# A change to a kernel

A Trainium2 kernel in Tile for eight cores. Each change is traced through the code before it is run; then its result is given, and at the end why.

## The inputs

From the reference program:

~~~python
kernel_name = 'mk_xattn_ffn_d1_seqx_r8_f5a9f1'
~~~

The reference program's inputs, by name, type and shape, before any split over the cores:

~~~text
x: bfloat16 [16, 256, 128]
ctx_1024: bfloat16 [16, 64, 128]
L0_xattn_Wk: bfloat16 [128, 128]
L0_xattn_Wv: bfloat16 [128, 128]
L0_xattn_bv: bfloat16 [128]
L0_xattn_Wq: bfloat16 [128, 128]
L0_xattn_bq: bfloat16 [128]
L0_xattn_Wo: bfloat16 [128, 128]
L0_xattn_bo: bfloat16 [128]
L0_ffn_Wr: bfloat16 [128, 8]
L0_ffn_br: bfloat16 [8]
L0_ffn_W1: bfloat16 [8, 128, 512]
L0_ffn_b1: bfloat16 [8, 512]
L0_ffn_g1: bfloat16 [8, 512]
L0_ffn_be1: bfloat16 [8, 512]
L0_ffn_W2: bfloat16 [8, 512, 128]
L0_ffn_b2: bfloat16 [8, 128]
L0_ffn_g2: bfloat16 [8, 128]
L0_ffn_be2: bfloat16 [8, 128]
~~~

## The kernel

This version passes the check below.

~~~python
import ml_dtypes
import numpy as np
from concourse import mybir
from concourse.libnrt import (
    PhysicalAddress,
    get_dma_mask_from_physical,
    logical_to_physical_core_id,
)
BF = mybir.dt.bfloat16
F16 = mybir.dt.float16
F32 = mybir.dt.float32
U32 = mybir.dt.uint32
AF = mybir.ActivationFunctionType
ALU = mybir.AluOpType
AX = mybir.AxisListType
ET = mybir.EngineType
EPS = 1e-5
CHIP = ("core_a", "core_b", "hbm")
def input_shard_spec():
    return {"x": (CHIP, None, None), "ctx_1024": (CHIP, None, None)}
def _route(arm, src_rank, dst_rank):
    base = arm.logical - arm.logical % 8
    s = logical_to_physical_core_id(base + src_rank, arm.node_id_4, trn_type="TRN2")
    d = logical_to_physical_core_id(base + dst_rank, arm.node_id_4, trn_type="TRN2")
    return PhysicalAddress.from_phys(d, node_id=arm.node_id_4), get_dma_mask_from_physical(s, d)
def kernel(tc, ins, outs):
    nc = tc.nc
    pe, act, dve, pool, sp = nc.tensor, nc.scalar, nc.vector, nc.gpsimd, nc.sync
    W = {k: ins["L0_ffn_" + k] for k in ("Wr", "br", "W1", "b1", "g1", "be1", "W2", "b2", "g2", "be2")}
    A = {k: ins["L0_xattn_" + k] for k in ("Wk", "Wv", "bv", "Wq", "bq", "Wo", "bo")}
    blob = np.zeros((128, 128 * 3 + 12 + 512), np.float32)
    eye = np.eye(128, dtype=np.float32)
    blob[:, 0:128] = eye
    blob[:, 128:256] = eye
    blob[127, 128:256] = -1.0
    blob[:, 255] = 0.0
    blob[0, 256 + 127] = 1.0
    for j in range(4):
        blob[j, 384 + j] = 1.0
        blob[j, 388 + j] = -1.0
        blob[4 + j, 388 + j] = 1.0
        blob[j, 396 + 128 * j:524 + 128 * j] = 1.0
    cdram = nc.inline_tensor(blob.astype(ml_dtypes.bfloat16), name="consts_bf")
    sb_cm = tc.sbuf_pool(name="sb", bufs=1)
    wk_cm = tc.sbuf_pool(name="wk", bufs=2)
    ps_cm = tc.psum_pool(name="ps", bufs=1)
    with sb_cm as sb, wk_cm as wk, ps_cm as ps:
        def T(shape, dt, name):
            return sb.tile(shape, dt, name=name)
        def PS(tag, shape, dt, name):
            return ps.tile(shape, dt, name=name, tag=tag, bufs={"z": 3, "h": 2, "a": 1, "s": 1, "m": 1}[tag])
        C = T([128, 908], BF, "C")
        IB = C[:, 0:128]
        X = T([128, 2, 2, 128], BF, "X")
        CTX = T([128, 128], BF, "CTX")
        WK, WQ, WV, WO = (T([128, 128], BF, n) for n in ("WK", "WQ", "WV", "WO"))
        W1 = T([128, 8, 512], BF, "W1")
        W2 = T([128, 8, 4, 128], BF, "W2")
        W1p = T([128, 8, 512], BF, "W1p")
        W2p = T([128, 8, 4, 128], BF, "W2p")
        GBR = T([16, 512], BF, "GBR")
        BQ = T([128, 2], BF, "BQ")
        BO = T([1, 128], BF, "BO")
        BR = T([1, 8], BF, "BR")
        WR = T([128, 8], BF, "WR")
        G2R = T([8, 128], BF, "G2R")
        FR = T([128, 2, 128], BF, "FR")
        B2R = T([8, 2, 128], BF, "B2R")
        ones = T([128, 128], BF, "ones")
        dve.memset(ones[:], 1.0)
        junk = T([128, 512], BF, "junk")
        dve.memset(junk[:], 0.0)
        IH = T([128, 128], F16, "IH")
        sp.dma_start(out=X[:], in_=ins["x"][:, :, :].rearrange("b (p a) d -> p b a d", a=2))
        act.dma_start(out=WQ[:], in_=A["Wq"][:, :])
        sp.dma_start(out=C[:, 0:396], in_=cdram[:, 0:396])
        act.dma_start(out=WK[:], in_=A["Wk"][:, :])
        act.preload_act_table_set("natural_log_exp_and_others")
        sp.dma_start(out=CTX[:], in_=ins["ctx_1024"][:, :, :].rearrange("b c d -> (b c) d"))
        sp.dma_start(out=WO[:], in_=A["Wo"][:, :])
        sp.dma_start(out=WV[:], in_=A["Wv"][:, :])
        pool.dma_start(out=BQ[:, 0:1], in_=A["bq"][:].rearrange("(p o) -> p o", o=1))
        pool.dma_start(out=BO[:], in_=A["bo"][:].rearrange("(o p) -> o p", o=1))
        pool.dma_start(out=BQ[:, 1:2], in_=A["bv"][:].rearrange("(p o) -> p o", o=1))
        pool.dma_start(out=GBR[0:8, :], in_=W["g1"][:, :])
        pool.dma_start(out=GBR[8:16, :], in_=W["be1"][:, :])
        pool.dma_start(out=W1p[127:128, :, :], in_=W["b1"][:, :].rearrange("(o e) f -> o e f", o=1))
        for e in range(0, 8, 2):
            sp.dma_start(out=W1[:, e:e + 2, :], in_=W["W1"][e:e + 2, :, :].rearrange("e d f -> d e f"))
            if e == 2:
                sp.dma_start(out=W2[:, 0:2], in_=W["W2"][0:2, :, :].rearrange("e (f c) d -> f e c d", c=4))
        for e in range(2, 8, 2):
            sp.dma_start(out=W2[:, e:e + 2], in_=W["W2"][e:e + 2, :, :].rearrange("e (f c) d -> f e c d", c=4))
        pool.dma_start(out=WR[:], in_=W["Wr"][:, :])
        pool.dma_start(out=BR[:], in_=W["br"][:].rearrange("(o p) -> o p", o=1))
        pool.memset(B2R[:], 0.0)
        pool.dma_start(out=C[:, 396:908], in_=cdram[:, 396:908])
        pool.memset(FR[:], 0.0)
        pool.dma_start(out=B2R[4:8], in_=W["b2"][:, :].rearrange("(g j) d -> j g d", g=2))
        pool.dma_start(out=G2R[:], in_=W["g2"][:, :])
        pool.dma_start(out=FR[4:8], in_=W["g2"][:, :].rearrange("(g j) d -> j g d", g=2))
        pool.dma_start(out=FR[8:12], in_=W["be2"][:, :].rearrange("(g j) d -> j g d", g=2))
        G2B = T([128, 2, 4, 128], BF, "G2B")
        FB = T([128, 2, 128], BF, "FB")
        pool.memset(G2B[:], 0.0)
        pool.memset(FB[:], 0.0)
        for j in range(4):
            sp.dma_start(out=G2B[4 + j:5 + j, :, j, :], in_=W["g2"][:, :].rearrange("(g j) d -> j g d", g=2)[j:j + 1])
        sp.dma_start(out=FB[8:12], in_=W["be2"][:, :].rearrange("(g j) d -> j g d", g=2))
        iota = T([128, 8], F32, "iota")
        pool.iota(iota[:], pattern=[[1, 8]], base=0, channel_multiplier=0, allow_small_or_imprecise_dtypes=True)
        eps1 = T([128, 1], F32, "eps1")
        dve.memset(eps1[:], EPS)
        one1 = T([128, 1], F32, "one1")
        dve.memset(one1[:], 1.0)
        xaT = T([128, 2, 256], F16, "xaT")
        dve.memset(xaT[:], 1.0)
        xnT = T([128, 4, 128], F16, "xnT")
        dve.memset(xnT[:], 1.0)
        VO = T([128, 2, 2, 128], F16, "VO")
        dve.memset(VO[:], 0.0)
        O512 = T([128, 32], BF, "O512")
        dve.memset(O512[:], 1.0 / 512)
        O128 = T([128, 32], BF, "O128")
        dve.memset(O128[:], 1.0 / 128)
        ONEH = T([1, 128], F16, "ONEH")
        dve.memset(ONEH[:], 1.0)
        jp = PS("z", [128, 512], F32, "jp")
        def warm(n, w=512, jp=jp):
            for _ in range(n):
                pe.matmul(jp[:, 0:w], lhsT=junk[:, 0:128], rhs=junk[:, 0:w], start=True, stop=True)
        XA = T([128, 4, 128], F16, "XA")
        XN = T([128, 4, 128], F16, "XN")
        st1 = T([128, 4, 6], F32, "st1")
        mv1 = T([128, 4, 2], F32, "mv1")
        lv1 = T([128, 4], F32, "lv1")
        rs1 = T([128, 4], F32, "rs1")
        P = T([128, 2, 2, 64], F16, "P")
        psm = T([128, 4], F32, "psm")
        nmx = T([128, 4], F32, "nmx")
        rinv = T([128, 4], F32, "rinv")
        PT = T([128, 2, 128], F16, "PT")
        X2 = T([128, 4, 128], F32, "X2")
        st2 = T([128, 4, 6], F32, "st2")
        mv2 = T([128, 4, 2], F32, "mv2")
        lv2s = T([128, 4], F32, "lv2s")
        rs2 = T([128, 4], F32, "rs2")
        def bn(b, src, st):
            for a in range(2):
                dve.bn_stats(st[:, 2 * b + a, :], src(2 * b + a))
        def ag(b, st, mv):
            for i in (2 * b, 2 * b + 1):
                dve.bn_aggr(mv[:, i, :], st[:, i, :])
        def rstd(b, mv, lv, rs):
            r = slice(2 * b, 2 * b + 2)
            act.activation(lv[:, r], mv[:, r, 1], AF.Ln, bias=eps1[:, 0:1])
            act.activation(rs[:, r], lv[:, r], AF.Exp, scale=-0.5)
        def norm(b, out, src, mv, rs):
            for i in (2 * b, 2 * b + 1):
                dve.tensor_scalar(out[:, i, :], src(i), mv[:, i, 0:1], rs[:, i:i + 1], op0=ALU.subtract, op1=ALU.mult)
        def turn(b, src, dst, tag="h"):
            tp = PS(tag, [128, 2, 128], F16, "tp")
            for a in range(2):
                pe.transpose(tp[:, a, :], src[:, 2 * b + a, :], IH[:])
            return lambda: act.copy(dst, tp[0:127, :, :])
        xs = lambda i: X[:, i // 2, i % 2, :]
        x2s = lambda i: X2[:, i, :]
        W1P = {}
        def prep_w1(e, tag="z"):
            w1_p = PS(tag, [128, 512], F32, "w1_p")
            pe.matmul(w1_p[:], lhsT=C[:, 128:256], rhs=W1[:, e, :], start=True, stop=True)
            return lambda eng=act.copy: eng(W1p[0:127, e, :], w1_p[0:127, :])
        GB = T([128, 8, 4, 2], BF, "GB")
        def prep_gb():
            gb_p = PS("m", [128, 4, 16], BF, "gb_p")
            for c in range(4):
                pe.transpose(gb_p[:, c, :], GBR[:, c::4], IB[0:16, 0:16])
            dve.tensor_copy(GB[:].rearrange("p e c s -> p c s e"), gb_p[:].rearrange("p c (s e) -> p c s e", s=2))
        def prep_w2(e):
            pool.tensor_tensor(W2p[:, e], W2[:, e], GB[:, e, :, 0:1].broadcast_to([128, 4, 128]), op=ALU.mult)
        CDB = T([128, 2, 4, 128], BF, "CDB")
        MSP = [T([128, 2, 128], BF, f"MSP{k}") for k in range(2)]
        MK = T([8, 4], F32, "MK")
        CDc = T([128, 2, 2, 4], BF, "CDc")
        def rows_a():
            cd_p = PS("a", [128, 2, 4, 2], F32, "cd_p")
            for e in range(8):
                for c in range(4):
                    pe.matmul(cd_p[:, e // 4, e % 4, :], lhsT=W2[:, e, c, :], rhs=GB[:, e, c, :], start=c == 0, stop=c == 3)
            act.copy(CDc[:].rearrange("p g s j -> p g j s"), cd_p[:])
        CDR = T([8, 2, 128], BF, "CDR")
        def rows_c():
            cdr_p = PS("a", [8, 2, 128], BF, "cdr_p")
            for g in range(2):
                pe.transpose(cdr_p[:, g, :], CDc[:, g].rearrange("p s j -> p (s j)"), IB)
            dve.tensor_tensor(CDR[:], cdr_p[:], B2R[:], op=ALU.add)
            for j in range(4):
                dve.tensor_scalar(CDB[0:8, :, j, :], CDR[:], MK[:, j:j + 1], None, op0=ALU.mult)
        G2T = T([128, 8], F32, "G2T")
        DG = T([128, 8, 128], BF, "DG")
        def prep_g2t():
            g2_p = PS("s", [128, 8], BF, "g2_p")
            pe.transpose(g2_p[:], G2R[:], IB[0:8, 0:8])
            dve.tensor_copy(G2T[:], g2_p[:])
        def prep_dg(e):
            pool.tensor_scalar(DG[:, e, :], IB, G2T[:, e:e + 1], None, op0=ALU.mult)
        WRp = T([128, 8], F16, "WRp")
        def prep_wr():
            wr_p = PS("s", [128, 8], F32, "wr_p")
            pe.matmul(wr_p[:], lhsT=C[:, 128:256], rhs=WR[:], start=True, stop=False)
            pe.matmul(wr_p[:], lhsT=C[0:1, 256:384], rhs=BR[0:1, :], start=False, stop=True)
            dve.tensor_copy(WRp[:], wr_p[:])
        LG = T([128, 4, 8], F32, "LG")
        mx8 = T([128, 4, 8], F32, "mx8")
        ix8 = T([128, 4, 8], U32, "ix8")
        ixf = T([128, 4, 2], F32, "ixf")
        dl = T([128, 4], F32, "dl")
        ex = T([128, 4], F32, "ex")
        gk = T([128, 4, 2], F32, "gk")
        exq = T([128, 4], F32, "exq")
        geq = T([128, 4, 2, 8], F32, "geq")
        gate = T([128, 4, 8], F32, "gate")
        CM = T([128, 2, 2, 2, 128], BF, "CM")
        gte = T([128, 4, 2, 8], F32, "gte")
        def router(part):
            if part == 0:
                lg_p = PS("m", [128, 4, 8], F32, "lg_p")
                for i in range(4):
                    pe.matmul(lg_p[:, i, :], lhsT=xnT[:, i, :], rhs=WRp[:], start=True, stop=True)
                dve.tensor_copy(LG[:], lg_p[:])
            elif part == 1:
                for i in range(4):
                    dve.max(mx8[:, i, :], LG[:, i, :])
                for i in range(4):
                    dve.max_index(ix8[:, i, :], mx8[:, i, :], LG[:, i, :])
                dve.tensor_tensor(dl[:], mx8[:, :, 1], mx8[:, :, 0], op=ALU.subtract)
                dve.tensor_copy(ixf[:], ix8[:, :, 0:2])
            elif part == 2:
                act.activation(ex[:], dl[:], AF.Exp)
                act.activation(exq[:], ex[:], AF.Ln, bias=one1[:, 0:1])
                act.activation(gk[:, :, 0], exq[:], AF.Exp, scale=-1.0)
                dve.tensor_tensor(geq[:], iota[:].rearrange("p (a k e) -> p a k e", a=1, k=1).broadcast_to([128, 4, 2, 8]), ixf[:].rearrange("p a (k e) -> p a k e", e=1).broadcast_to([128, 4, 2, 8]), op=ALU.is_equal)
                pool.tensor_tensor(gk[:, :, 1], gk[:, :, 0], ex[:], op=ALU.mult)
                pool.tensor_tensor(gte[:], geq[:], gk[:].rearrange("p a (k e) -> p a k e", e=1).broadcast_to([128, 4, 2, 8]), op=ALU.mult)
                pool.tensor_tensor(gate[:], gte[:, :, 0, :], gte[:, :, 1, :], op=ALU.add)
            else:
                for g in range(2):
                    pool.tensor_copy(CM[:, :, g, :, 8:12], gate[:, :, 4 * g:4 * g + 4].rearrange("p (b a) e -> p b a e", b=2))
        OUT = [T([128, 2, 128], BF, f"OUT{b}") for b in range(2)]
        RCV = [T([128, 7, 256], BF, f"RCV{b}") for b in range(2)]
        H, HQ, Z, ST, ACC, WW, WWQ, VEE, R1, R2, S2, MSB, PR, GC = ({} for _ in range(14))
        def mm1(i, hc):
            b, e = i // 8, i % 8
            xr = xnT[:, 2 * b:2 * b + 2, :].rearrange("p a t -> p (a t)")
            if hc == 0:
                H[i] = wk.tile([128, 4, 256], BF, name="H", bufs=4)
                HQ[i] = wk.tile([128, 4, 256], BF, name="HQ", bufs=4)
            hp = PS("h", [128, 2, 256], F32, "hp")
            for k in range(2):
                pe.matmul(hp[:, k, :], lhsT=W1p[:, e, 2 * hc + k::4], rhs=xr, start=True, stop=True)
            act.activation(H[i][:, 2 * hc:2 * hc + 2, :], hp[:], AF.Relu)
        def sq(i, hc):
            hs = slice(2 * hc, 2 * hc + 2)
            eng = pool if hc == 0 and 3 <= i < 15 else dve
            eng.tensor_tensor(HQ[i][:, hs, :], H[i][:, hs, :], H[i][:, hs, :], op=ALU.mult)
        HS, HQS = {}, {}
        def pair(i):
            HS[i] = wk.tile([128, 2, 256], BF, name="HS", bufs=3)
            dve.tensor_tensor(HS[i][:], H[i][:, 0:2, :], H[i][:, 2:4, :], op=ALU.add)
        def pairq(i):
            HQS[i] = wk.tile([128, 2, 256], BF, name="HQS", bufs=3)
            dve.tensor_tensor(HQS[i][:], HQ[i][:, 0:2, :], HQ[i][:, 2:4, :], op=ALU.add)
        def mm2(i):
            g, j, e = i // 4, i % 4, i % 8
            if j % 2 == 0:
                Z[g, j // 2] = PS("z", [128, 2, 256], F32, "zt")
            z = Z[g, j // 2]
            for c in range(4):
                pe.matmul(z[:, j % 2, :], lhsT=W2p[:, e, c, :], rhs=H[i][:, c, :], start=c == 0 and j % 2 == 0, stop=False)
        def stat(i):
            g, j = i // 4, i % 4
            if j == 0:
                ST[g] = PS("s", [128, 2, 2, 4, 32], F32, "st")
            n = 2 if i in HS else 4
            for s, src in ((0, HS.get(i, H[i])), (1, HQS.get(i, HQ[i]))):
                for t in range(2):
                    for c in range(n):
                        pe.matmul(ST[g][:, t, s, j, :], lhsT=src[:, c, 128 * t:128 * t + 128], rhs=O512[:], start=c == 0, stop=c == n - 1)
        def s1a(g, fill=()):
            fill = list(fill)
            st = ST[g][:, :, :, :, 0]
            MSB[g] = MSP[g % 2]
            msq = wk.tile([128, 2, 4], F32, name="msq")
            ve = wk.tile([128, 2, 4], F32, name="ve")
            lv = wk.tile([128, 2, 4], F32, name="lv")
            VEE[g] = wk.tile([128, 2, 4], F32, name="vee")
            m = wk.tile([128, 2, 4], F32, name="m")
            dve.tensor_copy(m[:], st[:, :, 0, :])
            if fill:
                fill.pop(0)()
            dve.tensor_tensor(msq[:], m[:], m[:], op=ALU.mult)
            if fill:
                fill.pop(0)()
            dve.scalar_tensor_tensor(ve[:], st[:, :, 1, :], EPS, msq[:], op0=ALU.add, op1=ALU.subtract)
            dve.tensor_scalar(ve[:], ve[:], EPS, None, op0=ALU.max)
            S1[g] = m, ve, lv
        S1 = {}
        def s1c(g):
            m, ve, lv = S1[g]
            act.activation(lv[:], ve[:], AF.Ln)
            act.activation(MSB[g][:, :, 4:8], lv[:], AF.Exp, scale=0.5)
            dve.tensor_copy(MSB[g][:, :, 0:4], m[:])
            dve.tensor_scalar(VEE[g][:], ve[:], EPS, None, op0=ALU.mult)
        def s1b(g):
            r1_p = PS("m", [128, 2, 128], BF, "r1_p")
            for t in range(2):
                pe.transpose(r1_p[:, t, :], MSB[g][:, t, :], IB)
            R1[g] = wk.tile([128, 256], BF, name="R1")
            dve.tensor_copy(R1[g][:], r1_p[:].rearrange("p t d -> p (t d)"))
        def s2u(g, k):
            for j in (2 * k, 2 * k + 1):
                pe.matmul(Z[g, k][:, j % 2, :], lhsT=CDB[:, g % 2, j, :], rhs=R1[g][:], start=False, stop=j % 2 == 1)
        def s2a(g, k, e1=act, e2=dve):
            if k == 0:
                WW[g] = wk.tile([128, 4, 256], BF, name="WW")
                WWQ[g] = wk.tile([128, 4, 256], BF, name="WWQ")
            ks = slice(2 * k, 2 * k + 2)
            if e1 is act:
                act.activation(WW[g][:, ks, :], Z[g, k][:], AF.Relu)
            else:
                dve.tensor_scalar(WW[g][:, ks, :], Z[g, k][:], 0.0, None, op0=ALU.max)
            if e2 is act:
                act.activation(WWQ[g][:, ks, :], WW[g][:, ks, :], AF.Square)
            else:
                e2.tensor_tensor(WWQ[g][:, ks, :], WW[g][:, ks, :], WW[g][:, ks, :], op=ALU.mult)
        def s2b(g):
            S2[g] = PS("m", [128, 2, 2, 4, 32], F32, "s2")
            for j in range(4):
                for s, src in ((0, WW[g]), (1, WWQ[g])):
                    for t in range(2):
                        pe.matmul(S2[g][:, t, s, j, :], lhsT=src[:, j, 128 * t:128 * t + 128], rhs=O128[:], start=True, stop=True)
        LV2, MU2 = {}, {}
        def s2c(g):
            s2 = S2[g][:, :, :, :, 0]
            msq2 = wk.tile([128, 2, 4], F32, name="msq2")
            v2 = wk.tile([128, 2, 4], F32, name="v2")
            LV2[g] = wk.tile([128, 2, 4], F32, name="lv2")
            MU2[g] = wk.tile([128, 2, 4], F32, name="mu2")
            if g >= 2:
                dve.tensor_scalar(CM[:, 1, g % 2, :, 4:8], s2[:, :, 0, :], -1.0, None, op0=ALU.mult)
            dve.tensor_copy(MU2[g][:], s2[:, :, 0, :])
            dve.tensor_tensor(msq2[:], MU2[g][:], MU2[g][:], op=ALU.mult)
            dve.tensor_tensor(v2[:], s2[:, :, 1, :], msq2[:], op=ALU.subtract)
            dve.scalar_tensor_tensor(v2[:], v2[:], 0.0, VEE[g][:], op0=ALU.max, op1=ALU.add)
            V2[g] = v2
        V2 = {}
        CMF = {g: T([128, 2, 4], F32, f"CMF{g}") for g in (2, 3)}
        def s2l(g):
            act.activation(LV2[g][:], V2[g][:], AF.Ln)
            act.activation(LV2[g][:], LV2[g][:], AF.Exp, scale=-0.5)
        def s2d(g):
            b, gg = g // 2, g % 2
            cm = CM[:, b, gg]
            gsl = gate[:, 2 * b:2 * b + 2, 4 * gg:4 * gg + 4]
            if g >= 2:
                dve.tensor_tensor(CMF[g][:], LV2[g][:], gsl, op=ALU.mult)
                return
            return [lambda: dve.tensor_tensor(cm[:, :, 0:4], LV2[g][:], gsl, op=ALU.mult),
                    lambda: dve.scalar_tensor_tensor(cm[:, :, 4:8], cm[:, :, 0:4], -1.0, MU2[g][:], op0=ALU.mult, op1=ALU.mult)]
        R2G = T([128, 256], BF, "R2G")
        def gate_rows():
            rg_p = PS("m", [128, 2, 128], BF, "rg_p")
            for t in range(2):
                pe.transpose(rg_p[:, t, :], CM[:, 1, 1, t, :], IB)
            act.copy(R2G[:], rg_p[:].rearrange("p t d -> p (t d)"))
        def s2e(g, eng=dve.tensor_copy, tag="m"):
            r2_p = PS(tag, [128, 2, 128], BF, "r2_p")
            for t in range(2):
                pe.transpose(r2_p[:, t, :], CM[:, g // 2, g % 2, t, :], IB)
            R2[g] = wk.tile([128, 256], BF, name="R2")
            eng(R2[g][:], r2_p[:].rearrange("p t d -> p (t d)"))
        BCF = {}
        def s2f(g):
            BCF[g] = wk.tile([128, 4, 256], BF, name="BCF")
            row = tc.dram_tile([4, 256], BF, name=f"row{g}")
            sp.dma_start(out=row[:, :], in_=R2[g][0:4, :])
            sp.dma_start(out=BCF[g][:], in_=row[:, :].rearrange("(o j) t -> o j t", o=1).broadcast_to([128, 4, 256]))
        def s3d(g, k, eng=dve):
            if k == 0:
                PR[g] = wk.tile([128, 4, 256], BF, name="PR")
            ks = slice(2 * k, 2 * k + 2)
            eng.tensor_tensor(PR[g][:, ks, :], BCF[g][:, ks, :], WW[g][:, ks, :], op=ALU.mult)
        def s3b(g, k):
            gg, b = g % 2, g // 2
            if k == 0:
                if gg == 0:
                    ACC[b] = PS("a", [128, 2, 128], F32, "acc")
                for t in range(2):
                    pe.matmul(ACC[b][:, t, :], lhsT=R2[g][:, 128 * t:128 * t + 128], rhs=FR[:, gg, :], start=gg == 0 and t == 0, stop=False)
            for t in range(2):
                for j in (2 * k, 2 * k + 1):
                    pe.matmul(ACC[b][:, t, :], lhsT=PR[g][:, j, 128 * t:128 * t + 128], rhs=DG[:, 4 * gg + j, :], start=False, stop=gg == 1 and j == 3 and t == 1)
        def finish(b):
            dve.tensor_tensor(OUT[b][:], ACC[b][:], X2[:, 2 * b:2 * b + 2, :], op=ALU.add)
        Y = {}
        def scaled_a(g, u):
            for j in range(4):
                for t in range(2):
                    pe.matmul(u[t][:, j, :], lhsT=WW[g][:, j, 128 * t:128 * t + 128], rhs=DG[:, 4 * (g % 2) + j, :], start=j == 0, stop=False)
            Y[g] = T([128, 2, 4, 128], BF, f"Y{g}")
            return u
        def scaled_b(g, u):
            dve.tensor_tensor(Y[g][:, 0], u[0][:], CMF[g][:, 0, :].rearrange("p (j d) -> p j d", d=1).broadcast_to([128, 4, 128]), op=ALU.mult)
            for j in range(2):
                act.mul(Y[g][:, 1, j, :], u[1][:, j, :], CMF[g][:, 1, j:j + 1])
        def scaled_d(g, u):
            dve.tensor_tensor(Y[g][:, 1, 2:4], u[1][:, 2:4, :], CMF[g][:, 1, 2:4].rearrange("p (j d) -> p j d", d=1).broadcast_to([128, 2, 128]), op=ALU.mult)
        def center(g, u):
            for t in range(2):
                pe.matmul(u[t][:], lhsT=R2[g][:, 128 * t:128 * t + 128], rhs=G2B[:, g % 2], start=False, stop=True)
        def fold(g):
            if g == 2:
                ACC[1] = PS("a", [128, 2, 128], F32, "acc")
            for t in range(2):
                pe.matmul(ACC[1][:, t, :], lhsT=(R2G if g == 3 else R2[g])[:, 128 * t:128 * t + 128], rhs=FB[:, g % 2, :], start=g == 2 and t == 0, stop=False)
        def scaled_c(g):
            for t, j in ((1, 0), (1, 1), (0, 0), (0, 1), (0, 2), (0, 3), (1, 2), (1, 3)):
                pe.matmul(ACC[1][:, t, :], lhsT=IB, rhs=Y[g][:, t, j, :], start=False, stop=g == 3 and j == 3 and t == 1)
        def nmax(b, t_p):
            dve.tensor_reduce(nmx[:, 2 * b:2 * b + 2], t_p[:], axis=AX.X, op=ALU.max, negate=True)
        def expo(b, t_p):
            for a in range(2):
                i = 2 * b + a
                act.activation(P[:, b, a, :], t_p[:, a, :], AF.Exp, bias=nmx[:, i:i + 1], accum_out=psm[:, i:i + 1])
        def scores(b, tag):
            t_p = PS(tag, [128, 2, 64], F32, "t_p")
            for a in range(2):
                pe.matmul(t_p[:, a, :], lhsT=xaT[:, b, 128 * a:128 * a + 128], rhs=MQ[:, 64 * b:64 * b + 64], start=True, stop=True)
            return t_p
        def ptrans(b, tag="h"):
            pt_p = PS(tag, [128, 128], F16, "pt_p")
            pe.transpose(pt_p[:], P[:, b].rearrange("p a k -> p (a k)"), IH[:])
            dve.tensor_copy(PT[:, b, :], pt_p[:])
            dve.reciprocal(rinv[:, 2 * b:2 * b + 2], psm[:, 2 * b:2 * b + 2])
        def attend(b, tag="s"):
            o_p = PS(tag, [128, 2, 128], F32, "o_p")
            pe.matmul(o_p[:], lhsT=PT[:, b, :], rhs=VO[:, b], start=True, stop=True)
            for a in range(2):
                i = 2 * b + a
                dve.scalar_tensor_tensor(X2[:, i, :], o_p[:, a, :], rinv[:, i:i + 1], X[:, b, a, :], op0=ALU.mult, op1=ALU.add)
        with tc.manual_schedule(engines={ET.PE, ET.Activation, ET.DVE, ET.Pool}):
            warm(6)
            bn(0, xs, st1)
            ag(0, st1, mv1)
            rstd(0, mv1, lv1, rs1)
            WQC = T([128, 128], F16, "WQC")
            dve.tensor_tensor(WQC[:, 0:127], WQ[:, 0:127], WQ[:, 127:128].broadcast_to([128, 127]), op=ALU.subtract)
            dve.bn_stats(st1[:, 2, :], X[:, 1, 0, :])
            dve.tensor_copy(IH[:], IB)
            dve.tensor_copy(WQC[:, 127:128], BQ[:, 0:1])
            norm(0, XA, xs, mv1, rs1)
            gt_p = PS("m", [128, 128], F32, "gt_p")
            pe.matmul(gt_p[:], lhsT=WK[:], rhs=WQC[:], start=True, stop=True)
            cT_p = PS("a", [128, 128], BF, "cT_p")
            pe.transpose(cT_p[:], CTX[:], IB)
            wo_p = PS("s", [128, 128], BF, "wo_p")
            pe.transpose(wo_p[:], WO[:], IB)
            GT = T([128, 128], F16, "GT")
            act.mul(GT[:], gt_p[:], float(1.0 / np.sqrt(128.0)))
            cdup = T([128, 2, 2, 64], BF, "cdup")
            act.copy(cdup[:], cT_p[:].rearrange("p (b o k) -> p b o k", b=2, o=1).broadcast_to([128, 2, 2, 64]))
            woT = T([128, 128], BF, "woT")
            dve.tensor_copy(woT[:], wo_p[:])
            x0 = turn(0, XA, xaT[0:127, 0, :].rearrange("p (a t) -> p a t", a=2))
            x0()
            m_p = PS("m", [128, 128], F32, "m_p")
            pe.matmul(m_p[:], lhsT=GT[:], rhs=cdup[:, :, 0, :], start=True, stop=True)
            dve.bn_stats(st1[:, 3, :], X[:, 1, 1, :])
            MQ = T([128, 128], F16, "MQ")
            dve.tensor_copy(MQ[:], m_p[:])
            hv_p = PS("h", [128, 128], F32, "hv_p")
            pe.matmul(hv_p[:], lhsT=WV[:], rhs=woT[:], start=True, stop=True)
            HV = T([128, 128], F16, "HV")
            act.copy(HV[:], hv_p[:])
            ag(1, st1, mv1)
            t0 = scores(0, "s")
            nmax(0, t0)
            rstd(1, mv1, lv1, rs1)
            vo_p = PS("a", [128, 2, 128], F32, "vo_p")
            for b in range(2):
                pe.matmul(vo_p[:, b, :], lhsT=cdup[:, b].rearrange("p a k -> p (a k)"), rhs=HV[:], start=True, stop=False)
                pe.matmul(vo_p[:, b, :], lhsT=ones[0:1, :], rhs=BO[0:1, :], start=False, stop=False)
                pe.matmul(vo_p[:, b, :], lhsT=BQ[:, 1:2].broadcast_to([128, 128]), rhs=woT[:], start=False, stop=True)
            expo(0, t0)
            norm(1, XA, xs, mv1, rs1)
            act.copy(VO[0:64, :, 0, :], vo_p[0:64, :, :])
            act.copy(VO[64:128, :, 1, :], vo_p[64:128, :, :])
            ptrans(0)
            w0 = prep_w1(0)
            w0()
            attend(0)
            x1 = turn(1, XA, xaT[0:127, 1, :].rearrange("p (a t) -> p a t", a=2))
            x1()
            w1 = prep_w1(1)
            w1()
            bn(0, x2s, st2)
            ag(0, st2, mv2)
            rstd(0, mv2, lv2s, rs2)
            dve.tensor_copy(MK[:], C[0:8, 388:392])
            w2 = prep_w1(2)
            prep_gb()
            warm(1)
            w2()
            t1 = scores(1, "m")
            norm(0, XN, x2s, mv2, rs2)
            warm(1)
            nmax(1, t1)
            n0 = turn(0, XN, xnT[0:127, 0:2, :])
            n0()
            prep_w2(0)
            prep_w2(1)
            w3 = prep_w1(3, "a")
            def paired(i):
                return 4 <= i < 14 and i % 4 != 3
            def sqs(i):
                if paired(i - 1) and i != 5:
                    pair(i - 1)
                    pairq(i - 1)
                sq(i, 0)
                sq(i, 1)
            for e in range(2, 8):
                prep_w2(e)
            w3(dve.tensor_copy)
            for z0 in (MSP[0], MSP[1], CDB, CM):
                dve.memset(z0[:], 0.0)
            for i in range(16):
                q, r = i // 4, i % 4
                if q >= 1 and r == 1:
                    s1a(q - 1, s2d(q - 2) if q >= 2 else [lambda: pair(i - 1), lambda: pairq(i - 1)])
                mm1(i, 0)
                mm1(i, 1)
                if i == 0:
                    expo(1, t1)
                    prep_wr()
                if i == 1:
                    prep_g2t()
                if i == 2:
                    attend(1, "m")
                if 1 <= i < 5:
                    prep_w1(3 + i, "a")(dve.tensor_copy if i < 2 else act.copy)
                if i == 2:
                    bn(1, x2s, st2)
                    ag(1, st2, mv2)
                    rstd(1, mv2, lv2s, rs2)
                if q >= 1 and r == 1:
                    s1c(q - 1)
                if q >= 2 and r == 0:
                    s2b(q - 2)
                    s2c(q - 2)
                if r == 0 or r == 3 or q == 0:
                    sqs(i)
                if i == 2:
                    norm(1, XN, x2s, mv2, rs2)
                if 4 <= i < 12 and i != 5:
                    prep_dg(i - 4)
                if i == 8:
                    prep_dg(1)
                if q >= 1 and r == 2:
                    s1b(q - 1)
                    sqs(i)
                if i >= 1:
                    mm2(i - 1)
                if q >= 2 and r == 1:
                    s2e(q - 2)
                    s2f(q - 2)
                if i == 13:
                    s3d(0, 0)
                    s3d(0, 1)
                if q >= 1 and r == 1:
                    sqs(i)
                if i == 5:
                    router(2)
                    router(3)
                if i == 3:
                    n1 = turn(1, XN, xnT[0:127, 2:4, :], "m")
                    n1()
                if i == 1:
                    ptrans(1, "m")
                if paired(i - 2):
                    stat(i - 2)
                if i >= 1 and not paired(i - 1):
                    stat(i - 1)
                if q >= 2 and r == 0:
                    s2l(q - 2)
                if i == 4:
                    router(1)
                if i == 2:
                    rows_a()
                if i == 3:
                    router(0)
                    rows_c()
                if i == 14:
                    gate_rows()
                    s3b(0, 0)
                    s3b(0, 1)
                if q >= 1 and r == 2:
                    s2u(q - 1, 0)
                    s2a(q - 1, 0)
                    s2u(q - 1, 1)
                    s2a(q - 1, 1)
                if i == 15:
                    s3d(1, 0, pool)
                    s3d(1, 1, pool)
            mm2(15)
            s2b(2)
            stat(15)
            s2c(2)
            uz = PS("z", [128, 4, 128], F32, "uz")
            jq = uz[:].rearrange("p j d -> p (j d)")
            s2e(2, act.copy)
            s1a(3)
            s1c(3)
            s2l(2)
            u2 = scaled_a(2, [PS("h", [128, 4, 128], F32, "u_p") for t in range(2)])
            center(2, u2)
            s1b(3)
            s2u(3, 0)
            s2u(3, 1)
            s2d(2)
            scaled_b(2, u2)
            s3b(1, 0)
            s3b(1, 1)
            s2a(3, 0, act, act)
            s2a(3, 1, dve, dve)
            u3 = scaled_a(3, [PS("s", [128, 4, 128], F32, "us"), uz])
            s2b(3)
            s2c(3)
            s2e(3, act.copy, "h")
            center(3, u3)
            scaled_d(2, u2)
            finish(0)
            fold(2)
            fold(3)
            scaled_c(2)
        o = outs[0][:, :, :].rearrange("(r b) (p a) d -> p r b (a d)", b=2, a=2)
        with tc.collective(replica_groups=[list(range(8))], shared_outs=[RCV[0][:], RCV[1][:]], sems=2) as cc:
            def send(arm, b):
                pa, mask = _route(arm, arm.logical % 8, 0)
                cc.remote_dma(RCV[b][:, arm.logical % 8 - 1], OUT[b][:].rearrange("p a d -> p (a d)"), remote_sem=cc.sems[b], pid=pa.pnc, routing_id=pa.rid, dma_engine_mask=mask)
            for arm in tc.SwitchCoreId([ET.Pool], n=256):
                if arm.logical % 8:
                    send(arm, 0)
                else:
                    cc.wait_entry_barrier(synchronizes=[RCV[0][:], RCV[1][:]])
            with tc.manual_schedule(engines={ET.PE, ET.Activation, ET.DVE, ET.Pool}):
                s2l(3)
                s2d(3)
                scaled_b(3, u3)
                scaled_d(3, u3)
                scaled_c(3)
                finish(1)
            for arm in tc.SwitchCoreId([ET.Pool, ET.SP], n=256):
                if arm.logical % 8:
                    send(arm, 1)
                else:
                    total = sum(_route(arm, r, 0)[1].bit_count() for r in range(1, 8))
                    for b in range(2):
                        sp.dma_start(out=o[:, 0, b], in_=OUT[b][:].rearrange("p a d -> p (a d)"))
                        cc.wait_inc(cc.sems[b], total, acquire=[RCV[b][:]])
                        sp.dma_start(out=o[:, 1:8, b], in_=RCV[b][:])
~~~

## The check

Each version is built for the chip and then run in the instruction-level simulator with its race detector on. The run must end, and the outputs must be finite and agree with the reference within bounds. A version can fail by a data race, a semaphore race, a deadlock, NaN or inf, wrong values, a read of memory that it has not written, or a refusal by the build. The simulator fills memory that was never written with NaN and refuses most reads of bytes that still belong to an earlier tile. Tile gives a tile its slot at its first write; tiles of one tag take their slots in the order in which the code first writes them, while other ready work may be reordered; a deadlock over slots is found when the kernel is built.

## Change 1, to the kernel above

~~~diff
--- before.py
+++ after.py
@@ -322,7 +322,7 @@
                 pe.matmul(Z[g, k][:, j % 2, :], lhsT=CDB[:, g % 2, j, :], rhs=R1[g][:], start=False, stop=j % 2 == 1)
         def s2a(g, k, e1=act, e2=dve):
             if k == 0:
-                WW[g] = wk.tile([128, 4, 256], BF, name="WW")
+                WW[g] = wk.tile([128, 4, 256], BF, name="WW", bufs=4)
                 WWQ[g] = wk.tile([128, 4, 256], BF, name="WWQ")
             ks = slice(2 * k, 2 * k + 2)
             if e1 is act:
@@ -372,12 +372,12 @@
             rg_p = PS("m", [128, 2, 128], BF, "rg_p")
             for t in range(2):
                 pe.transpose(rg_p[:, t, :], CM[:, 1, 1, t, :], IB)
-            act.copy(R2G[:], rg_p[:].rearrange("p t d -> p (t d)"))
+            dve.tensor_copy(R2G[:], rg_p[:].rearrange("p t d -> p (t d)"))
         def s2e(g, eng=dve.tensor_copy, tag="m"):
             r2_p = PS(tag, [128, 2, 128], BF, "r2_p")
             for t in range(2):
                 pe.transpose(r2_p[:, t, :], CM[:, g // 2, g % 2, t, :], IB)
-            R2[g] = wk.tile([128, 256], BF, name="R2")
+            R2[g] = wk.tile([128, 256], BF, name="R2", bufs=4)
             eng(R2[g][:], r2_p[:].rearrange("p t d -> p (t d)"))
         BCF = {}
         def s2f(g):
@@ -546,7 +546,7 @@
                     prep_g2t()
                 if i == 2:
                     attend(1, "m")
-                if 1 <= i < 5:
+                if 1 <= i < 3:
                     prep_w1(3 + i, "a")(dve.tensor_copy if i < 2 else act.copy)
                 if i == 2:
                     bn(1, x2s, st2)
@@ -573,14 +573,8 @@
                 if q >= 2 and r == 1:
                     s2e(q - 2)
                     s2f(q - 2)
-                if i == 13:
-                    s3d(0, 0)
-                    s3d(0, 1)
                 if q >= 1 and r == 1:
                     sqs(i)
-                if i == 5:
-                    router(2)
-                    router(3)
                 if i == 3:
                     n1 = turn(1, XN, xnT[0:127, 2:4, :], "m")
                     n1()
@@ -592,23 +586,28 @@
                     stat(i - 1)
                 if q >= 2 and r == 0:
                     s2l(q - 2)
-                if i == 4:
+                if i == 6:
                     router(1)
+                if i == 7:
+                    router(2)
+                    router(3)
+                if 3 <= i < 5:
+                    prep_w1(3 + i, "a")(act.copy)
                 if i == 2:
                     rows_a()
                 if i == 3:
                     router(0)
                     rows_c()
-                if i == 14:
-                    gate_rows()
-                    s3b(0, 0)
-                    s3b(0, 1)
                 if q >= 1 and r == 2:
                     s2u(q - 1, 0)
                     s2a(q - 1, 0)
                     s2u(q - 1, 1)
                     s2a(q - 1, 1)
+                if i == 14:
+                    s3d(0, 0, pool)
+                    s3d(0, 1, pool)
                 if i == 15:
+                    gate_rows()
                     s3d(1, 0, pool)
                     s3d(1, 1, pool)
             mm2(15)
@@ -623,6 +622,8 @@
             s2l(2)
             u2 = scaled_a(2, [PS("h", [128, 4, 128], F32, "u_p") for t in range(2)])
             center(2, u2)
+            s3b(0, 0)
+            s3b(0, 1)
             s1b(3)
             s2u(3, 0)
             s2u(3, 1)
~~~

### Trace

1. The diff, in its order.
 - `s2a`: tag `WW` in pool `wk` goes to `bufs=4` (2 KiB per partition each).
 - `gate_rows`: the copy of `rg_p` (PSUM tag "m") into `R2G` moves from ACT to DVE.
 - `s2e`: tag `R2` goes to `bufs=4` (512 B each).
 - Loop: `prep_w1(3 + i, "a")` at its old place runs only for i = 1, 2; for i = 3, 4 it runs later in the trip.
 - `s3d(0, *)` leaves i == 13 on DVE and goes to i == 14 on Pool.
 - `router(1)` moves from i = 4 to 6; `router(2)` and `router(3)` move from 5 to 7.
 - `gate_rows` moves from i = 14 to 15.
 - `s3b(0, *)` moves from i = 14 to the tail after `center(2, u2)`; it touches `ACC[0]`, PSUM tag "a".

2. `WW` lifetimes. First writes: `s2a(0,0)` at i = 6, `s2a(1,0)` at 10, `s2a(2,0)` at 14, `s2a(3,0)` in the tail. At i = 14 the `s2a(2, ...)` block stands before the new `s3d(0, 0, pool)`, which still reads `WW[0]`. Would `WW[2]` wait for a slot that a later instruction frees? With two slots `WW[0]` and `WW[1]` would both be held. With `bufs=4` each of the four tiles has its own slot, so nothing waits. `WWQ` keeps two slots: `WWQ[0]` is last read by `s2b(0)` at i = 8, `WWQ[1]` by `s2b(1)` at i = 12, before `WWQ[2]` at 14 and `WWQ[3]` in the tail.

3. `R2` lifetimes. Writes: `s2e(0)` at i = 9, `s2e(1)` at 13, `s2e(2, act.copy)` and `s2e(3, act.copy, "h")` in the tail. `s3b(0,0)` now reads `R2[0]` after `s2e(2)`. Four slots hold four tiles, so `s2e(2)` overwrites nothing and waits for nothing.

4. `PR` and `BCF` have two slots and are made only for g = 0, 1. `PR[0]` now lives to the tail, but no third `PR` is written. `BCF[0]` is loaded by `s2f(0)` at i = 9 and `BCF[1]` at 13, both before their Pool reads at 14 and 15.

5. Is Pool legal for `s3d(0)`? `BCF[g]`, `WW[g]` and `PR[g]` are `wk` tiles in SBUF, bf16. The Trainium skill (PSUM page) bars GpSimd from PSUM only, and none is read here. `WW[0]` comes from ACT and `BCF[0]` from a DMA; these are tile accesses, so Tile inserts the waits. On Pool the neighbour before it at i = 14 is `sq(14, 0)`, and after it `s3d(1, ...)`. They write disjoint tiles.

6. PSUM tag "a", one slot. First writes in order: `gt`-phase users, `w1_p` for e = 3, then e = 4 (i = 1), e = 5 and `cd_p` (i = 2), then at i = 3 `w1_p` for e = 6 and `cdr_p`, at i = 4 `w1_p` for e = 7, then `ACC[0]` in the tail, then `ACC[1]` in `fold(2)`. At i = 3 the new `prep_w1` line precedes `rows_c()`, and its `act.copy` is issued in the same statement, so the slot frees before `cdr_p` is written. `cdr_p` is last read by `dve.tensor_tensor(CDR[:], cdr_p[:], ...)`, before e = 7. `ACC[0]` is last read by `finish(0)`, which precedes `fold(2)`. No cycle.

7. Are the late weights ready? `mm1(6, ...)` reads `W1p[:, 6]` at i = 6, written at i = 3. `mm1(7, ...)` reads e = 7 at i = 7, written at i = 4. Row 127 comes from the early `b1` DMA. Both writes precede the reads in code, so real data is read.

8. `ACC[0]` accumulation. `s3b(0, 0)` writes with `start=gg == 0 and t == 0`, then `s3b(0,1)`, and later `s3b(1,0)`, `s3b(1,1)`. The Trainium skill (PSUM page) says a first matmul clears the written bits of its whole bank and writes to clear bits overwrite; so t = 1 overwrites first and accumulates after. Between `s3b(0, 1)` and `s3b(1, 0)` stand `s1b(3)` (tag "m") and `s2u(3, *)` (tag "z"): other banks. The sum remains whole. `FR` and all eight `DG` columns are written by i = 11.

9. Router. `router(0)` at i = 3 fills `LG`, untouched until i = 6. `router(1)` at 6 writes `mx8`, `dl`, `ixf`; at 7 `router(2)` makes `gk`, `geq`, `gate` and `router(3)` writes `CM[..., 8:12]`. First reader of `gate` after `router(3)`: `s2d(0)` lambdas inside `s1a(1, ...)` at i = 9. First reader of the `CM` columns: the transposes of `s2e(0)` at i = 9. Both after i = 7. The memset of `CM` precedes the loop, so it does not wipe them. The `s1a(0, ...)` of i = 5 uses `pair` and `pairq`, not `gate`.

10. `gate_rows` at i = 15 reads `CM[:, 1, 1]`. Columns 8:12 are from `router(3)`. Columns 4:8 are written by `s2c(3)` only in the tail, so they are zero here, as before. Consumer: `fold(3)` multiplies `R2G` by `FB[:, 1]`, which is nonzero only in rows 8:12 (`FB[8:12]` after a zero memset). Right values. The "m" slot: the preceding user `r1_p` of `s1b(2)` at i = 14 is read by DVE into `R1[2]` before; `rg_p` is freed by the DVE copy at 15; then `s2b(2)` takes "m" in the tail. The DVE copy reads one bf16 PSUM tensor and writes bf16 SBUF; the PSUM page allows VectorE reads of any dtype.

11. Could the tail block on "h" or "z"? `s3b(0, *)` needs only `PR[0]` (Pool, i = 14) and tag "a". Pool's `s3d` waits on DMA results that descend from `R2[0]` and `R2[1]`, copied at i = 9 and 13. No PE instruction of the tail stands upstream of that Pool work. `s1b(3)` is issued after `s3b(0)` on PE, and its input does not feed `PR[0]`. No cycle.

12. Space. Growth is 2 × 2048 + 2 × 512 = 5120 B per partition. The main `sb` tiles (`W1`, `W2`, `W1p`, `W2p` at 8 KiB each, `RCV` 7 KiB, `Y` 4 KiB and smaller ones) come to roughly 75 KiB and `wk` to under 50 KiB, far below the approximately 208 KiB usable on the SBUF page.

13. Weighing. No step left a fault. The riskiest access is `s3b(0, 0)` reading `R2[0]` after `s2e(2)`, together with `s3d(0)` reading `WW[0]` after `s2a(2)`; both close with `name="R2", bufs=4` and `name="WW", bufs=4`. The single "a" slot closes because `finish(0)` precedes `fold(2)`. The forecast is that this version passes.

Verdict before the run: it passes the check (chance of passing: 93 in 100).

### Result

The version passed the check.

## Why change 1 passed

A near version deadlocked:

~~~text
concourse.bass_interp.DeadlockException: Deadlock detected!
Tile R2_1169 (needed by I-1170, InstTensorCopy from kernel.py::381) is waiting for a slot of tag 'R2' (without tag= or offset=, a tile's tag is its name) of pool 'wk' (bufs=2); all of that tag's slots are held by R2_1012, R2_823.
If the tiles on a line above must be live at the same time, raise bufs= for their tag or give some of them another tag.
Core 0, ins I-1180, InstActivation from kernel.py::310 deadlocked waiting for instruction I-1170, InstTensorCopy from kernel.py::381 to start in instruction I-1180
[cut]
~~~

From that version to this one:

~~~diff
--- before.py
+++ after.py
@@ -323,5 +323,5 @@
         def s2a(g, k, e1=act, e2=dve):
             if k == 0:
-                WW[g] = wk.tile([128, 4, 256], BF, name="WW")
+                WW[g] = wk.tile([128, 4, 256], BF, name="WW", bufs=4)
                 WWQ[g] = wk.tile([128, 4, 256], BF, name="WWQ")
             ks = slice(2 * k, 2 * k + 2)
@@ -378,5 +378,5 @@
             for t in range(2):
                 pe.transpose(r2_p[:, t, :], CM[:, g // 2, g % 2, t, :], IB)
-            R2[g] = wk.tile([128, 256], BF, name="R2")
+            R2[g] = wk.tile([128, 256], BF, name="R2", bufs=4)
             eng(R2[g][:], r2_p[:].rearrange("p t d -> p (t d)"))
         BCF = {}
~~~

The change keeps `R2[0]` and `WW[0]` in use longer. `s3b(0, 0)` now runs in the tail, after `s2e(2, act.copy)`, and reads `R2[0]`; `s3b(1, 0)` then reads `R2[1]`. When `s2e(2)` writes `R2[2]`, both earlier tiles still have readers to come. `R2[g] = wk.tile([128, 256], BF, name="R2", bufs=4)` gives all four tiles a slot of their own.

The near version lacks that argument, so the pool's `bufs=2` holds. Its message says so: `R2_1169` needs a slot of tag 'R2' and all are held by `R2_1012, R2_823`, which are `R2[1]` and `R2[0]`, the only two written before it. PE must pass `center(2, u2)`, which reads `R2[2]`, before the `s3b` matmuls that would free a slot, while the copy into `R2[2]` waits for that slot.

In the kernel before the change, `s3b(0, *)` stood at i = 14, ahead of `s2e(2)`, so two slots sufficed.

`WW` also has old tiles live at a newer write: `s2a(2, 0)` at i = 14 writes `WW[2]` before `s3d(0, 0, pool)` and the i = 15 `s3d(1, ...)` read `WW[0]` and `WW[1]`. Those reads are on Pool, though, and need nothing that comes after that write on ACT, so by the code two slots would make `WW[2]` wait for `s3d(0, *)` without closing a cycle. `bufs=4` removes the wait. No run tests it alone: the message names only `R2`.

On a chip. No chip run of this version is shown, and a pass in the simulator leaves that open.

The trace in hindsight. The forecast was right. Step 3 decided it; step 2's count for `WW` is right too, but by the code two slots there would have cost a wait and no deadlock. One false step: step 11 says that `s3b(0, *)` "needs only `PR[0]`" and tag "a", but it also reads `R2[0]`, `FR` and `DG`, all written before the tail. Step 6's "`gt`-phase users" is loose: the early "a" tiles are `cT_p` and `vo_p`, while `gt_p` itself is "m". Step 12's "roughly 75 KiB" was an estimate and holds: the printed `sb` tiles sum to about 74.5 KiB, and `wk` to about 45.6 KiB, far under the limit. The run settles the slot and space doubts.

To carry over. When a read of a rotating tile is moved later, past the first write of a newer tile of its tag, count the tiles live at that write against the tag's `bufs`, and follow the data dependencies and, where `manual_schedule` fixes it, each engine's program order from the waiting write to the read that would free a slot.
